# A change to a kernel

A Trainium2 kernel in raw Bass. Each change is traced through the code before it is run; then its result is given, and at the end why.

## The inputs

From the reference program:

~~~python
kernel_name = 'mk_flamingo_gated_d2_seqx_r4_423b48'
~~~

The reference program's inputs, by name, type and shape:

~~~text
x: float32 [8, 256, 512]
ctx_2048: float32 [8, 256, 512]
mask_BxS2_bk0: bool [8, 256]
g_xattn: float32 [2]
g_ffn: float32 [2]
L0_xattn_ssm_kernel: float32 [32, 512]
L0_xattn_D: float32 [32]
L0_ffn_w1: float32 [1408, 512]
L0_ffn_w2: float32 [1408, 512]
L0_ffn_w3: float32 [512, 1408]
L1_ffn_w1: float32 [2048, 512]
L1_ffn_w2: float32 [2048, 512]
L1_ffn_w3: float32 [512, 2048]
~~~

## The kernel

This version passes the check below. Parts that the changes do not touch are left out, as marked.

~~~python
from contextlib import ExitStack
import concourse.bass as bass
from concourse import mybir
ALU = mybir.AluOpType
ACT = mybir.ActivationFunctionType
F32 = mybir.dt.float32
BF16 = mybir.dt.bfloat16
FP16 = mybir.dt.float16
U8 = mybir.dt.uint8
AX = mybir.AxisListType
P = 128
MAGIC = 1.5 * 2.0 ** 23
QMAX = 127.0
TINY = 1e-5
LN_EPS = 1e-5
NEG = -1e30
USCALE = 256.0
GSIZE = 64
def at(v, off, dims):
    return bass.AP(v.tensor, v.offset + off, [v.ap[0]] + dims)
def flamingo_two_layers(nc, xc, cx, ctxt_in, ctx_in, mask, g_xattn, g_ffn, taps_in, dskip, a_w, b_w, out):
    NT = xc.shape[0]
    L = xc.shape[2]
    B, C = ctx_in.shape[0], ctx_in.shape[1]
    H = taps_in.shape[0]
    E = C // H
    LB = L // P
    HALVES = C // P
    FA = a_w.shape[2] // LB
    FB = b_w.shape[2] // LB
    JA, JB = FA // P, FB // P
    G = 2
    NP = 36
    EX = 12
    SLOTS = 40
    NKV = LB * G * B * NP
    NCX = LB * G * B * EX
    TAP = taps_in.shape[1]
    AW = LB * FA
    AC = AW // 4
    BCH = 1024
    NBC = 3 * LB * FB // BCH
    PERW = NBC // 3
    NCB = FB // 512
    NGX, NGH = L // GSIZE, FB // GSIZE
    SC = 1.0 / float(L) ** 0.5
    CA = [(0, 512), (512, 512), (1024, 384)]
    UPA = [(2, 3), (0, 1), (4, 5)]
    CONV_ORDER = (2, 3, 0, 1)
    assert L == 512 and C == 256 and E == 8 and B == 8 and NT == H // G == B * HALVES and FA == 1408 and FB == 2048
    with ExitStack() as ctx:
        def sb(name, shape, dt=F32):
            return ctx.enter_context(nc.sbuf_tensor(name, shape, dt))
        def sem(name):
            return ctx.enter_context(nc.semaphore(name))
# ... lines 56 to 80 left out
        R_A = 0
        R_C = 8448
        R_F = R_C + 8192
        R_B = R_F + 10240
        R_M = R_B + 12288
        SPACE = R_M + 4608
        arena = sb("phase_space", [P, SPACE])
        def view(off, shape, dt=F32):
            n = 1
            for s in shape:
                n *= s
            words = n if dt == F32 else n // 2
            v = arena[:, off:off + words]
            if dt != F32:
                v = v.bitcast(dt)
            if len(shape) == 1:
                return v
            names = "abcd"[:len(shape)]
            return v.rearrange(f"p ({' '.join(names)}) -> p {' '.join(names)}", **dict(zip(names, shape)))
        a_wT = [view(R_A, [LB, FA], BF16), view(R_A + AW // 2, [LB, FA], BF16), view(R_A + AW, [JA, L], BF16)]
        a_flat = [view(R_A + w * AW // 2, [AW], BF16) for w in range(3)]
        kp_sb = view(R_A, [TAP])[0:H, :]
        kv = [view(R_C + k * NKV, [LB, G, B * NP]) for k in range(2)]
        cx_sb = [view(R_C + 2 * NKV + k * NCX, [NCX]) for k in range(2)]
        ctxT = view(R_C, [B, LB, C])
        prod = [[view(R_F + (2 * k + hh) * 32 * SLOTS, [32 * SLOTS]) for hh in range(G)] for k in range(2)]
        toep = [view(R_C + 2 * NKV + 2 * NCX + k * G * L, [G, L]) for k in range(2)]
        w_in = [view(R_B + k * AW, [AW]) for k in range(2)]
        xh_c = [view(R_B + 2 * AW + k * L, [L]) for k in range(2)]
        q_ext = [view(off, [G, 384]) for off in (R_M, R_M + 768, R_F + 5120)]
        res = [view(R_M + 1536 + k * L, [LB, P]) for k in range(3)]
        rt = [view(R_M + 3072 + k * L, [L]) for k in range(2)]
        fa_h = [view(R_F + k * FA, [FA]) for k in range(2)]
        fa_ti = [view(R_F + 2816 + k * FA // 2, [FA], BF16) for k in range(2)]
        fa_hT = [view(R_F + 4224 + k * FA // 2, [JA, P], BF16) for k in range(2)]
        fa_s = [view(R_F + 5632 + k * 512, [512]) for k in range(2)]
        fa_xh = [view(R_F + 6656 + k * L, [L]) for k in range(2)]
        fa_q = [view(R_F + 7680 + k * L, [L]) for k in range(2)]
        fa_qi = [view(R_F + 8704 + k * L // 2, [L], BF16) for k in range(2)]
        fa_qT = [view(R_F + 9216 + k * L // 2, [LB, P], BF16) for k in range(4)]
        b_wT = [view(R_B, [LB, FB], FP16), view(R_B + LB * FB // 2, [LB, FB], FP16),
                view(R_B + LB * FB, [JB, L], FP16)]
        b_flat = view(R_B, [3 * LB * FB], FP16)
        b_in = [view(R_M + k * BCH, [BCH]) for k in range(2)]
        b_early = [view(R_B + AW + k * BCH, [BCH]) for k in range(2)]
        at_neg = view(R_M + 2048, [B, C])
        mask_u8 = view(R_M + 4096, [B * C // 2], BF16).bitcast(U8)
        at_xT = [view(R_A + k * L, [LB, P]) for k in range(2)]
        at_v = [view(R_A + 1024 + k * C, [C]) for k in range(4)]
        at_p = [view(R_A + 2048 + k * C, [C]) for k in range(4)]
        at_pT = [view(R_A + 3072 + k * C, [HALVES, P]) for k in range(2)]
        at_mem = [view(off, [HALVES, L]) for off in (R_A + 3584, R_A + 4608, R_F, R_F + 1024, R_F + 2048, R_F + 4096,
                                                     R_A + 6656, R_F + 3072)]
        at_xh = fa_xh
        fb_h = [view(R_F + k * FB, [FB]) for k in range(2)]
        fb_s = [view(R_F + 4096 + k * 512, [512]) for k in range(2)]
        fb_xh = [view(R_F + 5120 + k * L, [L]) for k in range(2)]
        fb_gx = [view(R_F + 6144 + k * 4 * NGX, [4, NGX]) for k in range(2)]
        fb_gh = [view(R_F + 6208 + k * 4 * NGH, [4, NGH]) for k in range(2)]
        fb_qT = [view(R_F + 7680 + k * L, [2, LB, P], FP16) for k in range(2)]
        fb_qp = [view(R_F + 8704 + k * L, [2, L], FP16) for k in range(2)]
        fb_q = [view(R_A + 5632 + k * L, [L]) for k in range(2)]
        fb_t = [view(R_C + k * FB, [FB]) for k in range(2)]
        fb_tp = [view(R_C + 4096 + k * FB, [2, FB], FP16) for k in range(2)]
        fb_hT = [view(R_A + k * FB, [2, JB, P], FP16) for k in range(2)]
        psum = ctx.enter_context(nc.psum_tensor("psum", [P, 8, 512], F32))
        def bank(i):
            return psum[:, i, :]
        def bank4(i):
            return psum[:, i, :].rearrange("p (k c) -> p k c", k=4)
        kpad = nc.dram_tensor("kpad", [H, TAP], F32, kind="Internal").ap()
        x2d = nc.dram_tensor("x_between", [HALVES, B, P, L], F32, kind="Internal").ap()
        out_t = out.rearrange("b (u p) l -> (b u) p l", p=P)
        s_gate = sem("gates_loaded")
        s_dk = sem("d_loaded")
        s_kin = sem("taps_loaded")
        s_dadd = sem("d_folded")
        s_dfirst = sem("d_first_loaded")
        s_tfix = sem("toeplitz_d_added")
        s_kpad = sem("taps_stored")
        s_id = sem("identity_zeroed")
        s_const = sem("constants_set")
        s_tanh = sem("gates_done")
        s_xl = [sem(f"x_loaded{i}") for i in range(NT)]
        s_cx = [sem(f"context_loaded{i}") for i in range(2)]
# ... lines 166 to 194 left out
        f_xT = [sem(f"a_x_transposed{i}") for i in range(4)]
        f_up = sem("a_up_done")
        f_si = sem("a_silu_done")
        f_h = sem("a_h_done")
# ... lines 199 to 201 left out
        f_hT = [sem(f"a_h_transposed{i}") for i in range(2)]
        f_dn = sem("a_down_done")
        f_r = sem("a_residual_done")
        f_st = [sem(f"x_stored{i}") for i in range(2)]
# ... lines 206 to 214 left out
        c_xt = sem("c_x_transposed")
        c_xe = sem("c_x_copied")
        c_sc = sem("scores_done")
        c_m = sem("mask_and_max_steps")
        c_ex = sem("exp_done")
# ... lines 220 to 248 left out
        LN_STEPS = (2, 3, 3, 3)
        def ln_sums(dve, stage, n):
            done = LN_STEPS[stage] * n
            nc.vector.bn_stats(ln_bn[:, stage, n % 2, :], x_sb[:, n, :]).then_inc(s_ln[stage], 1)
            dve.wait_ge(s_ln[stage], done + 1)
            nc.vector.bn_aggr(ln_ag[:, stage, n, :], ln_bn[:, stage, n % 2, :]).then_inc(s_ln[stage], 1)
            if stage > 0:
                dve.wait_ge(s_ln[stage], done + 2)
                nc.vector.tensor_scalar(ln_nm[:, stage, n:n + 1], ln_ag[:, stage, n, 0:1], -1.0, None, ALU.mult
                                        ).then_inc(s_ln[stage], 1)
        def ln_root(pool, stage, n):
            pool.wait_ge(s_ln[stage], LN_STEPS[stage] * (n + 1))
            nc.gpsimd.tensor_scalar(ln_ve[:, stage, n:n + 1], ln_ag[:, stage, n, 1:2], LN_EPS, 1.0, ALU.add, ALU.mult
                                    ).then_inc(s_rs[stage], 1)
            pool.wait_ge(s_rs[stage], 2 * n + 1)
            nc.gpsimd.tensor_tensor(ln_rs[:, stage, n:n + 1], ln_ve[:, stage, n:n + 1], neg_half[:, :], ALU.pow
                                    ).then_inc(s_rs[stage], 1)
        def ln_norm(pool, stage, n, dst, s_done):
            pool.wait_ge(s_rs[stage], 2 * n + 2)
            nc.gpsimd.tensor_scalar(dst, x_sb[:, n, :], ln_nm[:, stage, n:n + 1], ln_rs[:, stage, n:n + 1],
                                    ALU.add, ALU.mult).then_inc(s_done, 1)
        def spread(row, groups):
            return row.unsqueeze(2).to_broadcast([P, groups, GSIZE])
        def grouped(v):
            return v.rearrange("p (g c) -> p g c", c=GSIZE)
        ABS_STEP = {(w, j): s for w, s in ((0, 2), (1, 4), (2, 9)) for j, s in ((0, s), (1, s), (2, s + 1), (3, s + 1))}
        ABS_STEP[1, 2] = 4
        TOT_STEP = {4: 0, 6: 1, 11: 2}
        TERN_STEP = {(w, j): s for w, s in ((0, 5), (1, 7), (2, 12)) for j, s in ((0, s), (1, s), (2, s + 1), (3, s + 1))}
        NBF = 6
        B_ORDER = tuple(range(2 * PERW, 2 * PERW + NBF)) + tuple(range(2 * PERW)) + tuple(range(2 * PERW + NBF, NBC))
        B_STEP = {10: (0,), 11: (1, 2), 14: (3, 4), 15: (5,)}
        def chunk_of(v, j, size):
            return v[:, j * size:(j + 1) * size]
        with nc.Block() as block:
            @block.sync
            def _(sp):
                def load_context(n):
                    if n >= 2:
                        sp.wait_ge(s_kv, n)
                        sp.wait_ge(s_sq, n - 1)
                    sp.dma_start(cx_sb[n % 2], cx[n]).then_inc(s_cx[n % 2], 16)
                def load_x(n):
                    sp.dma_start(x_sb[:, n, :], xc[n]).then_inc(s_xl[n], 16)
                def load_toeplitz(n):
                    if n >= 2:
                        sp.wait_ge(s_y, 2 * n - 2)
                    if n == 2:
                        sp.wait_ge(s_kpad, 16)
                    rows = (kpad if n >= 2 else taps_in)[n * G:n * G + G, :]
                    sp.dma_start(toep[n % 2], bass.AP(rows.tensor, rows.offset, [[1, P], [TAP, G], [1, L]])
                                 ).then_inc(s_tp[n % 2], 16)
                def load_weight(w, j):
                    if w == 2:
                        sp.wait_ge(s_wr, 4)
                        sp.wait_ge(s_ws, 4)
                    sp.dma_start(chunk_of(w_in[w % 2], j, AC), a_w[w][:, j * AC:(j + 1) * AC]).then_inc(s_w[w][j], 16)
                def turn_x(t):
                    sp.wait_ge(f_qi, t + 1)
                    if t >= 4:
                        sp.wait_ge(f_up, 3 * (t - 4) + 3)
                    sp.dma_start_transpose(fa_qT[t % 4], fa_qi[t % 2]).then_inc(f_xT[t % 4], 16)
                def turn_hidden(t):
                    sp.wait_ge(f_ti, t + 1)
                    if t >= 2:
                        sp.wait_ge(f_dn, t - 1)
                    sp.dma_start_transpose(fa_hT[t % 2], fa_ti[t % 2]).then_inc(f_hT[t % 2], 16)
                def store_between(t):
                    sp.wait_ge(f_r, t + 1)
                    dst = x2d[t // B]
                    sp.dma_start(bass.AP(dst.tensor, dst.offset + (t % B) * 2 * E * L, [[P * L, B], [L, 2 * E], [1, L]]),
                                 x_sb[:, t, :]).then_inc(f_st[t // B], 16)
                def reload(i):
                    if i % B == 0:
                        sp.wait_ge(f_st[i // B], 16 * B)
                    sp.dma_start(x_sb[:, i, :], x2d[i // B, i % B]).then_inc(s_xl[i], 16)
# ... lines 325 to 336 left out
                def load_rows(b):
                    if b == 0:
                        sp.wait_ge(s_y, 2 * NT)
                    sp.dma_start(ctxT[:, b, :, :].rearrange("p l c -> p (l c)"), ctxt_in[b]).then_inc(c_ctx[b], 16)
                def load_memory(b):
                    if b == 0:
                        sp.wait_ge(f_up, 3 * NT)
                    if b == 2:
                        sp.wait_ge(f_r, NT)
                    sp.dma_start(at_mem[b], ctx_in[b].rearrange("(u p) l -> p u l", p=P)).then_inc(c_mem[b], 16)
# ... lines 347 to 372 left out
                for t in range(NT + 1):
# ... lines 374 to 381 left out
                    if t >= 3:
                        store_between(t - 3)
                    if t % 4 == 0 and t < NT:
                        load_rows(t // 4)
                    if t % 2 == 1 and t < NT - 1:
                        load_b(NBF + (t - 1) // 2)
                    if 12 <= t < NT:
# ... lines 389 to 408 left out
                def fb_turn_x(n):
                    k = n % 2
                    sp.wait_ge(g_hi, n + 1)
                    sp.wait_ge(g_lo, n + 1)
                    if n >= 2:
                        sp.wait_ge(g_up, n * NCB - NCB)
                    sp.dma_start_transpose(fb_qT[k].rearrange("p a k c -> p (a k) c"),
                                           fb_qp[k].rearrange("p a l -> p (a l)")).then_inc(g_xT[k], 16)
# ... lines 417 to 444 left out
            def _(pool):
                def pairs(n):
# ... lines 447 to 451 left out
                    kv_k = kv[k].rearrange("p l g c -> p (l g c)")
                    last = nc.gpsimd.tensor_tensor(at(kv_k, E, [[NP, rows], [E, 3], [1, E]]),
                                                   at(cx_sb[k], 0, [[EX, rows], [0, 3], [1, E]]),
                                                   at(cx_sb[k], 1, [[EX, rows], [1, 3], [1, E]]), ALU.mult)
                    if n == 0:
                        last.then_inc(s_kv, 1)
                        return
                    nc.gpsimd.tensor_tensor(at(kv_k, 32, [[NP, rows], [1, 4]]), at(cx_sb[k], 0, [[EX, rows], [1, 4]]),
                                            at(cx_sb[k], 4, [[EX, rows], [1, 4]]), ALU.mult).then_inc(s_kv, 1)
                def conv_offset(n):
                    pool.wait_ge(s_rs[0], 2 * n + 2)
                    nc.gpsimd.tensor_scalar(ln_off[:, n:n + 1], ln_ag[:, 0, n, 0:1], ln_rs[:, 0, n:n + 1], -1.0,
                                            ALU.mult, ALU.mult).then_inc(s_off, 1)
                def finish_heads(n, hh):
                    pool.wait_ge(s_fold2, 2 * n + hh + 1)
                    if n >= 3:
                        pool.wait_ge(s_rt, n - 2)
                    pr = prod[n % 2][hh]
                    dst = at(res[n % 3].rearrange("p l c -> p (l c)"), hh * E, [[2 * E, LB * B], [1, E]])
                    nc.gpsimd.tensor_tensor(dst, at(pr, 0, [[SLOTS, LB * B], [1, E]]), at(pr, E, [[SLOTS, LB * B], [1, E]]),
                                            ALU.add).then_inc(s_fold3, 1)
                    pool.wait_ge(s_fold3, 2 * n + hh + 1)
                    nc.gpsimd.tensor_tensor(dst, dst, at(pr, 32, [[SLOTS, LB * B], [1, E]]), ALU.add).then_inc(s_res, 1)
                def add_result(n):
                    pool.wait_ge(s_re, n + 1)
                    nc.gpsimd.tensor_tensor(x_sb[:, n, :], x_sb[:, n, :], rt[n % 2], ALU.add).then_inc(s_r0, 1)
                def a_norm(t):
                    ln_root(pool, 1, t)
                    if t >= 2:
                        pool.wait_ge(f_q, t - 1)
                    ln_norm(pool, 1, t, fa_xh[t % 2], f_xn)
                def a_integers_x(t):
                    pool.wait_ge(f_q, t + 1)
                    if t >= 2:
                        pool.wait_ge(f_xT[(t - 2) % 4], 16 * ((t - 2) // 4 + 1))
                    nc.gpsimd.tensor_scalar(fa_qi[t % 2], fa_q[t % 2], -MAGIC, 1.0, ALU.add, ALU.mult).then_inc(f_qi, 1)
                def a_integers_h(t):
                    pool.wait_ge(f_t, t + 1)
                    if t >= 2:
                        pool.wait_ge(f_hT[t % 2], 16 * (t // 2))
                    nc.gpsimd.tensor_scalar(fa_ti[t % 2], fa_h[t % 2], -MAGIC, 1.0, ALU.add, ALU.mult).then_inc(f_ti, 1)
                def c_norm(i):
                    ln_root(pool, 2, i)
                    if i >= 2:
                        pool.wait_ge(c_xt, i - 1)
                    else:
                        pool.wait_ge(f_q, NT)
                    ln_norm(pool, 2, i, at_xh[i % 2], c_xh)
                def b_norm(n):
                    ln_root(pool, 3, n)
                    if n >= 2:
                        pool.wait_ge(g_x, 8 * (n - 2) + 8)
                    ln_norm(pool, 3, n, fb_xh[n % 2], g_xn)
# ... lines 505 to 512 left out
                pool.wait_ge(s_const, 5)
                pairs(0)
                for n in range(3):
                    ln_root(pool, 0, n)
                    conv_offset(n)
                for n in range(NT):
                    if n + 1 < NT:
                        pairs(n + 1)
                    if n >= NT - 2:
                        a_integers_x(n + 2 - NT)
                    if n >= 1:
                        finish_heads(n - 1, 1)
                    if n + 3 < NT:
                        ln_root(pool, 0, n + 3)
                        conv_offset(n + 3)
                    if n >= 2:
                        add_result(n - 2)
                    if NT - 4 <= n < NT - 1:
                        a_norm(n + 4 - NT)
                    finish_heads(n, 0)
                for t in range(NT + 1):
                    if t == 1:
                        add_result(NT - 2)
                    if t == 2:
                        add_result(NT - 1)
                    if t >= 1:
                        a_integers_h(t - 1)
                    if t < NT - 2:
                        a_integers_x(t + 2)
                    if t < NT - 3:
                        a_norm(t + 3)
                    if t == 0:
                        finish_heads(NT - 1, 1)
                    if t == 4:
                        pool.wait_ge(c_mk, 16)
                        nc.gpsimd.tensor_scalar(at_neg, mask_u8.rearrange("p (b c) -> p b c", b=B), -1.0, -NEG,
                                                ALU.add, ALU.mult).then_inc(c_neg, 1)
                    if t >= NT - 2 and t < NT:
                        c_norm(t - (NT - 2))
                for i in range(NT):
                    if i + 2 < NT:
                        c_norm(i + 2)
                    if 6 <= i < 8:
                        b_norm(i - 6)
                    if 10 <= i < 12:
                        b_norm(i - 8)
                for n in range(NT - 1):
                    if n + 4 < NT:
                        b_norm(n + 4)
                    pool.wait_ge(g_r, n + 1)
                    pool.dma_start(out_t[(n % B) * HALVES + n // B], x_sb[:, n, :]).then_inc(g_st[n % 2], 16)
                for k in range(2):
                    pool.wait_ge(g_st[k], 16 * (NT // 2 - k))
                pool.wait_ge(f_st[1], 16 * (B + 1))
            @block.tensor
            def _(pe):
                def turn_q(n):
                    pe.wait_ge(s_xh, n + 1)
                    if n >= 2:
                        pe.wait_ge(s_qc, n)
                        pe.wait_ge(s_prod, 2 * n - 3)
                    for lb in range(LB):
                        last = nc.tensor.transpose(bank4(4 if n == 1 else 0)[:, lb, :], xh_c[n % 2][:, lb * P:lb * P + P], ident[:, :])
                    last.then_inc(s_xt, 1)
                def turn_result(n, to, freed):
                    pe.wait_ge(s_res, 2 * n + 2)
                    pe.wait_ge(s_prod, freed)
                    for lb in range(LB):
                        last = nc.tensor.transpose(bank4(to)[:, lb, :], res[n % 3][:, lb, :], ident[:, :])
                    last.then_inc(s_rt, 1)
                def conv_block(n, hh, lo):
                    for li in range(lo + 1):
                        last = nc.tensor.matmul(at(bank(4 * hh + lo), 0, [[64, B], [1, NP]]),
                                                toep[n % 2][:, hh, (lo - li) * P:(lo - li + 1) * P],
                                                kv[n % 2][:, li, hh, :], start=(li == 0), stop=(li == lo))
                    return last
                def first_conv():
                    pe.wait_ge(s_kv, 2)
                    pe.wait_ge(s_sq, 1)
# ... lines 592 to 604 left out
                def conv(n):
# ... lines 606 to 614 left out
                    for lo in CONV_ORDER:
                        if lo == 0 and n + 1 < NT:
                            pe.wait_ge(s_qc, n + 2)
                        last = conv_block(n, 0, lo)
                    last.then_inc(s_y, 1)
                    pe.wait_ge(s_prod, 2 * n)
                    if n >= 2:
                        turn_result(n - 2, 5, 2 * n)
                    if n in TOT_STEP:
                        w = TOT_STEP[n]
                        pe.wait_ge(s_red, w + 1)
                        nc.tensor.matmul(bank(4)[:, w:w + 1], ones[:, :], tot[:, w:w + 1], start=True, stop=True
                                         ).then_inc(s_tot, 1)
                    for lo in CONV_ORDER:
                        if n in TOT_STEP and lo == 0:
                            pe.wait_ge(s_mean, 2 * TOT_STEP[n] + 1)
                        if n >= 2 and lo == 1:
                            pe.wait_ge(s_re, n - 1)
                        last = conv_block(n, 1, lo)
                    last.then_inc(s_y, 1)
                def a_chunk(t, c):
                    c0, w = CA[c]
                    if t >= 1:
                        pe.wait_ge(f_h, 3 * (t - 1) + c + 1)
                    elif c == 2:
                        pe.wait_ge(s_prod, 2 * NT)
                    else:
                        pe.wait_ge(s_prod, 2 * NT - 1)
                    for part in range(2):
                        for kk in range(LB):
                            last = nc.tensor.matmul(bank(UPA[c][part])[:, 0:w], fa_qT[t % 4][:, kk, :],
                                                    a_wT[part][:, kk, c0:c0 + w],
                                                    start=(kk == 0), stop=(kk == LB - 1))
                    last.then_inc(f_up, 1)
                def a_down_product(t):
                    pe.wait_ge(f_hT[t % 2], 16 * (t // 2 + 1))
                    if t >= 2:
                        pe.wait_ge(f_r, t - 1)
                    else:
                        pe.wait_ge(s_re, NT - 1 + t)
                    for c in range(JA):
                        last = nc.tensor.matmul(bank(6 + t % 2), fa_hT[t % 2][:, c, :], a_wT[2][:, c, :],
                                                start=(c == 0), stop=(c == JA - 1))
                    last.then_inc(f_dn, 1)
                def c_turn_x(i):
                    pe.wait_ge(c_xh, i + 1)
                    if i >= 2:
                        pe.wait_ge(c_xe, i - 1)
                    else:
                        pe.wait_ge(f_h, 3 * NT - 1)
                    for lb in range(LB):
                        last = nc.tensor.transpose(bank4(i % 2)[:, lb, :], at_xh[i % 2][:, lb * P:lb * P + P], ident[:, :])
                    last.then_inc(c_xt, 1)
                def scores(i):
                    pe.wait_ge(c_xe, i + 1)
                    pe.wait_ge(c_ctx[i % B], 16)
                    if i >= 2:
                        pe.wait_ge(c_m, 2 * i - 3)
                    else:
                        pe.wait_ge(f_h, 3 * NT - 2)
                    for c in range(LB):
                        last = nc.tensor.matmul(bank(2 + i % 2)[:, 0:C], at_xT[i % 2][:, c, :], ctxT[:, i % B, c, :],
                                                start=(c == 0), stop=(c == LB - 1))
                    last.then_inc(c_sc, 1)
                def turn_p(i):
                    pe.wait_ge(c_ex, i + 1)
                    if i >= 1:
                        pe.wait_ge(c_pe, i)
                    else:
                        pe.wait_ge(f_h, 3 * NT)
                    for c in range(HALVES):
                        last = nc.tensor.transpose(bank4(4)[:, c, :], at_p[i % 4][:, c * P:c * P + P], ident[:, :])
                    last.then_inc(c_pt, 1)
                def readout(i):
                    pe.wait_ge(c_pe, i + 1)
                    pe.wait_ge(c_mem[i % B], 16)
                    if i >= 2:
                        pe.wait_ge(c_r, i - 1)
                    elif i == 1:
                        pe.wait_ge(f_r, NT - 1)
                    for c in range(HALVES):
                        last = nc.tensor.matmul(bank(5 + i % 2), at_pT[i % 2][:, c, :], at_mem[i % B][:, c, :],
                                                start=(c == 0), stop=(c == HALVES - 1))
                    last.then_inc(c_ro, 1)
                def b_chunk(n, c):
                    m = NCB * n + c
                    if m >= 3:
                        pe.wait_ge(g_h, m - 2)
                    elif m == 0:
                        pe.wait_ge(c_xe, NT)
                    elif m == 1:
                        pe.wait_ge(c_m, 2 * NT)
                    else:
                        pe.wait_ge(c_pe, NT)
                        pe.wait_ge(c_r, NT - 1)
                    for w in range(2):
                        for kk in range(2 * LB):
                            last = nc.tensor.matmul(bank(2 * (m % 3) + w), fb_qT[n % 2][:, kk % 2, kk // 2, :],
                                                    b_wT[w][:, kk // 2, c * 512:(c + 1) * 512],
                                                    start=(kk == 0), stop=(kk == 2 * LB - 1))
                    last.then_inc(g_up, 1)
                def b_down(n):
                    k = n % 2
                    if n >= 2:
                        pe.wait_ge(g_r, n - 1)
                    elif n == 0:
                        pe.wait_ge(c_r, NT)
                    else:
                        pe.wait_ge(t_fac, 2)
                    for half in range(2):
                        pe.wait_ge(h_T[k][half], 32 * (n // 2 + 1))
                        for c in range(half * JB // 2, (half + 1) * JB // 2):
                            for part in range(2):
                                last = nc.tensor.matmul(bank(6 + k), fb_hT[k][:, part, c, :], b_wT[2][:, c, :],
                                                        start=(c == 0 and part == 0), stop=(c == JB - 1 and part == 1))
                    last.then_inc(g_dn, 1)
                pe.wait_ge(s_const, 5)
                first_conv()
                for n in range(1, NT):
                    conv(n)
                for t in range(NT):
                    pe.wait_ge(f_xT[t % 4], 16 * (t // 4 + 1))
                    if t == 0:
                        pe.wait_ge(s_ws, 12)
                    a_chunk(t, 0)
                    a_chunk(t, 1)
                    a_chunk(t, 2)
                    if t >= 2:
                        a_down_product(t - 2)
                    if t < 2:
                        turn_result(NT - 2 + t, 6 + t, 2 * NT)
                c_turn_x(0)
                c_turn_x(1)
                for i in range(NT):
                    scores(i)
                    if i == 0:
                        a_down_product(NT - 2)
                    if i >= 1:
                        turn_p(i - 1)
                    if 1 <= i < NT - 1:
                        c_turn_x(i + 1)
                    if i == 1:
                        a_down_product(NT - 1)
                    if i >= 2:
                        readout(i - 2)
                    if i == NT - 2:
                        pe.wait_ge(t_red, 1)
                        pe.wait_ge(f_r, NT)
                        nc.tensor.matmul(bank(7)[:, 0:2], ones[:, :], tot[:, 4:6], start=True, stop=True).then_inc(t_tot, 1)
                pe.wait_ge(g_xT[0], 16)
                pe.wait_ge(s_bs, NBF + 2 * PERW)
                b_chunk(0, 0)
                turn_p(NT - 1)
                readout(NT - 2)
                b_chunk(0, 1)
                readout(NT - 1)
                for n in range(NT):
                    if n >= 1:
                        pe.wait_ge(g_xT[n % 2], 16 * (n // 2 + 1))
                    for c in range(2 if n == 0 else 0, NCB):
                        b_chunk(n, c)
                    if n == 2:
                        pe.wait_ge(s_bs, NBC)
                    if 2 <= n < NT - 2:
                        b_down(n - 2)
                    if n == 2:
                        pe.wait_ge(t_red, 2)
                        pe.wait_ge(t_fac, 1)
                        nc.tensor.matmul(bank(7)[:, 2:3], ones[:, :], tot[:, 6:7], start=True, stop=True).then_inc(t_tot, 1)
                for n in range(NT - 4, NT):
                    b_down(n)
            @block.scalar
            def _(act):
                def copy_q(n):
                    act.wait_ge(s_xt, n + 1)
                    if n >= 3:
                        act.wait_ge(s_fold, 2 * n - 4)
                    src = bank(4 if n == 1 else 0)
                    dst = q_ext[n % 3].rearrange("p g c -> p (g c)")
                    nc.scalar.activation(at(dst, 0, [[384, G], [EX, LB * B], [1, E]]),
                                         at(src, 0, [[E, G], [2 * E, LB * B], [1, E]]), ACT.Copy)
                    nc.scalar.activation(at(dst, E, [[384, G], [EX, LB * B], [1, 4]]),
                                         at(src, 0, [[E, G], [2 * E, LB * B], [1, 4]]), ACT.Copy).then_inc(s_qc, 1)
                def square(n):
                    act.wait_ge(s_cx[n % 2], 16 * (n // 2 + 1))
                    if n >= 2:
                        act.wait_ge(s_y, 2 * n - 2)
                    kv_k = kv[n % 2].rearrange("p l g c -> p (l g c)")
                    nc.scalar.activation(at(kv_k, 0, [[NP, LB * G * B], [1, E]]),
                                         at(cx_sb[n % 2], 0, [[EX, LB * G * B], [1, E]]), ACT.Square).then_inc(s_sq, 1)
                def norm_q(n):
                    act.wait_ge(s_off, n + 1)
                    if n >= 2:
                        act.wait_ge(s_xt, n - 1)
                    nc.scalar.activation(xh_c[n % 2], x_sb[:, n, :], ACT.Identity, bias=ln_off[:, n:n + 1],
                                         scale=ln_rs[:, 0, n:n + 1]).then_inc(s_xh, 1)
                def copy_result(n, bk):
                    act.wait_ge(s_rt, n + 1)
                    if n >= 2:
                        act.wait_ge(s_r0, n - 1)
                    nc.scalar.activation(rt[n % 2], bank(bk), ACT.Copy, scale=gates[:, 0:1]).then_inc(s_re, 1)
                def sum_weight(w, j):
                    act.wait_ge(s_w[w][j], 16)
                    nc.scalar.activation(chunk_of(a_flat[w], j, AC), chunk_of(w_in[w % 2], j, AC), ACT.Abs,
                                         accum_out=a_abs[:, w, j:j + 1]).then_inc(s_wa, 1)
                def ternary(w, j):
                    if j == 0:
                        act.wait_ge(s_mean, 2 * w + 2)
                    src = chunk_of(w_in[w % 2], j, AC)
                    nc.scalar.activation(src, src, ACT.Identity, bias=magic[:, 0:1], scale=a_inv[:, w:w + 1]
                                         ).then_inc(s_wr, 1)
                    act.wait_ge(s_wr, 4 * w + j + 1)
                    nc.scalar.activation(chunk_of(a_flat[w], j, AC), src, ACT.Sign, bias=magic[:, 1:2]).then_inc(s_ws, 1)
                def a_round_x(t):
                    act.wait_ge(f_xs, 4 * t + 3)
                    if t >= 2:
                        act.wait_ge(f_qi, t - 1)
                    nc.scalar.activation(fa_q[t % 2], fa_xh[t % 2], ACT.Identity, bias=magic[:, 0:1],
                                         scale=sm[:, t % 4, 2:3]).then_inc(f_q, 1)
                def a_silu(t, c):
                    w = CA[c][1]
                    m = 3 * t + c
                    act.wait_ge(f_up, m + 1)
                    if c == 0:
                        act.wait_ge(f_xs, 4 * t + 4)
                    if m >= 2:
                        act.wait_ge(f_h, m - 1)
                    nc.scalar.activation(fa_s[m % 2][:, 0:w], bank(UPA[c][0])[:, 0:w], ACT.Silu,
                                         scale=sm[:, t % 4, 3:4]).then_inc(f_si, 1)
                def a_round_h(t):
                    act.wait_ge(f_hs, 4 * t + 3)
                    nc.scalar.activation(fa_h[t % 2], fa_h[t % 2], ACT.Identity, bias=magic[:, 0:1],
                                         scale=sm[:, t % 4, 7:8]).then_inc(f_t, 1)
                def sign_b(q):
                    j, raw = B_ORDER[q], (b_early if q < NBF else b_in)[q % 2]
                    act.wait_ge(s_b[q % 2], 16 * (q // 2 + 1))
                    nc.scalar.activation(chunk_of(b_flat, j, BCH), raw, ACT.Sign).then_inc(s_bs, 1)
                    act.wait_ge(s_bs, q + 1)
                    nc.scalar.activation(raw, raw, ACT.Abs,
                                         accum_out=b_abs[:, j // PERW, j % PERW:j % PERW + 1]).then_inc(s_ba, 1)
                def c_copy_x(i):
                    act.wait_ge(c_xt, i + 1)
                    if i >= 2:
                        act.wait_ge(c_sc, i - 1)
                    else:
                        act.wait_ge(f_up, 3 * NT)
                    nc.scalar.activation(at_xT[i % 2], bank4(i % 2), ACT.Copy).then_inc(c_xe, 1)
                def softmax(i):
                    act.wait_ge(c_m, 2 * i + 2)
                    if i >= 4:
                        act.wait_ge(c_pt, i - 3)
                        act.wait_ge(c_ws, 2 * i - 6)
                    nc.scalar.activation(at_p[i % 4], at_v[i % 4], ACT.Exp, bias=asm[:, i % 4, 0:1],
                                         accum_out=asm[:, i % 4, 1:2]).then_inc(c_ex, 1)
                def copy_p(i):
                    act.wait_ge(c_pt, i + 1)
                    if i >= 2:
                        act.wait_ge(c_ro, i - 1)
                    nc.scalar.activation(at_pT[i % 2], bank4(4)[:, 0:HALVES, :], ACT.Copy).then_inc(c_pe, 1)
                def fb_round_x(n):
                    act.wait_ge(g_x, 8 * n + 8)
                    nc.scalar.activation(fb_q[n % 2], fb_q[n % 2], ACT.Identity, bias=magic[:, 0:1]).then_inc(g_q, 1)
                def fb_high_x(n):
                    act.wait_ge(g_u, n + 1)
                    if n >= 2:
                        act.wait_ge(g_xT[n % 2], 16 * (n // 2))
                    nc.scalar.activation(fb_qp[n % 2][:, 0, :], fb_q[n % 2], ACT.Copy).then_inc(g_hi, 1)
                act.dma_start(d_first[:, :], dskip[0:2 * G].rearrange("(a n) -> a n", a=1).to_broadcast([P, 2 * G])
                              ).then_inc(s_dfirst, 16)
                square(0)
                act.dma_start(kp_sb, taps_in).then_inc(s_kin, 16)
                act.dma_start(d_sb[:, :], dskip.rearrange("(h a) -> h a", a=1)).then_inc(s_dk, 16)
                act.dma_start(gates[:, 0:2], g_xattn.rearrange("(a n) -> a n", a=1).to_broadcast([P, 2])
                              ).then_inc(s_gate, 16)
                act.dma_start(gates[:, 2:4], g_ffn.rearrange("(a n) -> a n", a=1).to_broadcast([P, 2])
                              ).then_inc(s_gate, 16)
                norm_q(0)
                norm_q(1)
                copy_q(0)
                act.wait_ge(s_gate, 32)
                nc.scalar.activation(gates[:, :], gates[:, :], ACT.Tanh).then_inc(s_tanh, 1)
                act.wait_ge(s_tanh, 1)
                act.wait_ge(s_const, 5)
                for n in range(NT):
                    if n == 2:
                        act.wait_ge(s_kpad, 16)
                    if n + 1 < NT:
                        copy_q(n + 1)
                        square(n + 1)
                    if n + 2 < NT:
                        norm_q(n + 2)
                    if n >= 2:
                        copy_result(n - 2, 5)
                    for w in range(3):
                        for j in range(4):
                            if ABS_STEP[w, j] == n:
                                sum_weight(w, j)
                            if TERN_STEP[w, j] == n:
                                ternary(w, j)
                    if n >= NT - 3:
                        a_round_x(n + 3 - NT)
                    for q in B_STEP.get(n, ()):
                        sign_b(q)
                for t in range(NT):
                    a_silu(t, 0)
                    if t >= 1:
                        a_round_h(t - 1)
                    a_silu(t, 1)
                    if 1 <= t < NT - 2:
                        a_round_x(t + 2)
                    a_silu(t, 2)
                    if t < 2:
                        copy_result(NT - 2 + t, 6 + t)
                    if t % 2 == 1 and t >= 3:
                        sign_b(NBF + (t - 3) // 2)
                c_copy_x(0)
                c_copy_x(1)
                a_round_h(NT - 1)
                for i in range(NT):
                    if i >= 1:
                        copy_p(i - 1)
                    if 1 <= i < NT - 1:
                        c_copy_x(i + 1)
                    softmax(i)
                    if 9 <= i < 11:
                        fb_round_x(i - 9)
                    if 11 <= i < 13:
                        fb_high_x(i - 11)
                    if i == 14:
                        fb_round_x(2)
                    if 4 <= i < 15:
                        sign_b(i + 9)
                def fb_silu(n, c):
                    m = NCB * n + c
                    act.wait_ge(g_up, m + 1)
                    if c == 0:
                        act.wait_ge(g_us, n + 1)
                    if m >= 2:
                        act.wait_ge(g_h, m - 1)
                    nc.scalar.activation(fb_s[m % 2], bank(2 * (m % 3)), ACT.Silu, scale=fb_sm[:, n % 4, 2:3]
                                         ).then_inc(g_si, 1)
                def round_h(n, half):
                    act.wait_ge(h_x, n * 9 + 8 + half)
                    cols = fb_t[n % 2][:, half * FB // 2:(half + 1) * FB // 2]
                    nc.scalar.activation(cols, cols, ACT.Identity, bias=magic[:, 0:1]).then_inc(h_q, 1)
                def high_h(n, g):
                    act.wait_ge(h_u, n * 2 + g // 2 + 1)
                    if n >= 2 and g % 2 == 0:
                        act.wait_ge(h_T[n % 2][g // 2], 32 * (n // 2))
                    nc.scalar.activation(fb_tp[n % 2][:, 0, g * 512:(g + 1) * 512], fb_t[n % 2][:, g * 512:(g + 1) * 512],
                                         ACT.Copy).then_inc(h_hi, 1)
                copy_p(NT - 1)
                for n in range(NT):
                    if n == NT - 2:
                        fb_round_x(NT - 1)
                    for c in range(NCB):
                        if c > 0 or n not in (1, 2):
                            fb_silu(n, c)
                        if n == 0 and c == 0:
                            fb_high_x(2)
                        if c == 2 and 2 <= n < NT - 2:
                            fb_round_x(n + 1)
                            fb_high_x(n + 1)
                        if c == 0 and n == NT - 2:
                            fb_high_x(NT - 1)
                    for half in range(2):
# ... lines 981 to 986 left out
            def _(dve):
# ... lines 988 to 1006 left out
                def fold_heads(n, hh):
                    dve.wait_ge(s_prod, 2 * n + hh + 1)
                    pr = prod[n % 2][hh]
                    rows = LB * B
                    nc.vector.tensor_tensor(at(pr, 0, [[SLOTS, rows], [1, 16]]), at(pr, 0, [[SLOTS, rows], [1, 16]]),
                                            at(pr, 16, [[SLOTS, rows], [1, 16]]), ALU.add).then_inc(s_fold2, 1)
                def a_weight_mean(w):
                    dve.wait_ge(s_tot, w + 1)
                    nc.vector.tensor_scalar(a_mean[:, w:w + 1], bank(4)[:, w:w + 1], 1.0 / (FA * L), TINY,
                                            ALU.mult, ALU.max).then_inc(s_mean, 1)
                def a_stats(t):
                    dve.wait_ge(s_r0, t + 1)
                    ln_sums(dve, 1, t)
# ... lines 1020 to 1031 left out
                def a_product(t, c):
                    c0, w = CA[c]
                    m = 3 * t + c
                    dve.wait_ge(f_si, m + 1)
                    if t == 0 and c == 0:
                        dve.wait_ge(s_res, 2 * NT - 2)
                    if t == 1 and c == 0:
                        dve.wait_ge(s_res, 2 * NT)
                    if t >= 2 and c == 0:
                        dve.wait_ge(f_ti, t - 1)
                    nc.vector.scalar_tensor_tensor(fa_h[t % 2][:, c0:c0 + w], bank(UPA[c][1])[:, 0:w], sm[:, t % 4, 4:5],
                                                   fa_s[m % 2][:, 0:w], ALU.mult, ALU.mult).then_inc(f_h, 1)
                def a_scale_h(t):
# ... lines 1045 to 1054 left out
                def a_residual(t):
                    dve.wait_ge(f_dn, t + 1)
                    dve.wait_ge(f_hs, 4 * t + 4)
                    nc.vector.scalar_tensor_tensor(x_sb[:, t, :], bank(6 + t % 2), sm[:, t % 4, 8:9], x_sb[:, t, :],
                                                   ALU.mult, ALU.add).then_inc(f_r, 1)
                def c_stats(i):
                    dve.wait_ge(s_xl[i], 32)
                    ln_sums(dve, 2, i)
                def masked(i):
                    dve.wait_ge(c_sc, i + 1)
                    if i >= 4:
                        dve.wait_ge(c_ex, i - 3)
                    else:
                        dve.wait_ge(c_neg, 1)
                    nc.vector.scalar_tensor_tensor(at_v[i % 4], bank(2 + i % 2)[:, 0:C], SC, at_neg[:, i % B, :],
                                                   ALU.mult, ALU.add).then_inc(c_m, 1)
                    dve.wait_ge(c_m, 2 * i + 1)
                    nc.vector.tensor_reduce(asm[:, i % 4, 0:1], at_v[i % 4], AX.X, ALU.max, negate=True).then_inc(c_m, 1)
                def weight(i):
                    dve.wait_ge(c_ex, i + 1)
                    nc.vector.reciprocal(asm[:, i % 4, 2:3], asm[:, i % 4, 1:2]).then_inc(c_ws, 1)
                    dve.wait_ge(c_ws, 2 * i + 1)
                    nc.vector.tensor_tensor(asm[:, i % 4, 3:4], asm[:, i % 4, 2:3], valid[:, i % B:i % B + 1], ALU.mult
                                            ).then_inc(c_ws, 1)
                def c_residual(i):
                    dve.wait_ge(c_ws, 2 * i + 2)
                    dve.wait_ge(c_ro, i + 1)
                    nc.vector.scalar_tensor_tensor(x_sb[:, i, :], bank(5 + i % 2), asm[:, i % 4, 3:4], x_sb[:, i, :],
                                                   ALU.mult, ALU.add).then_inc(c_r, 1)
                def b_stats(i):
                    dve.wait_ge(c_r, i + 1)
                    ln_sums(dve, 3, i)
# ... lines 1087 to 1101 left out
                def fb_scale_x(n):
                    k = n % 2
                    dve.wait_ge(g_xn, n + 1)
                    group_scales(fb_xh[k], fb_gx[k], (fb_sm[:, n % 4, 0:1], fb_sm[:, n % 4, 1:2]), g_x, 8 * n)
                    if n >= 2:
                        dve.wait_ge(g_hi, n - 1)
                    nc.vector.tensor_tensor(grouped(fb_q[k]), grouped(fb_xh[k]), spread(fb_gx[k][:, 2, :], NGX), ALU.mult
                                            ).then_inc(g_x, 1)
                def fb_up_scales(n):
                    k = n % 4
                    nc.vector.tensor_scalar(fb_sm[:, k, 2:4], b_fac[:, 0:2], fb_sm[:, k, 0:1], None, ALU.mult
                                            ).then_inc(g_us, 1)
                def fb_deq_x(n):
                    k = n % 2
                    dve.wait_ge(g_q, n + 1)
                    dve.wait_ge(g_x, 8 * n + 7)
                    nc.vector.scalar_tensor_tensor(grouped(fb_q[k]), grouped(fb_q[k]), MAGIC,
                                                   spread(fb_gx[k][:, 3, :], NGX), ALU.subtract, ALU.mult
                                                   ).then_inc(g_u, 1)
                def fb_low_x(n):
                    dve.wait_ge(g_hi, n + 1)
                    nc.vector.tensor_tensor(fb_qp[n % 2][:, 1, :], fb_q[n % 2], fb_qp[n % 2][:, 0, :], ALU.subtract
                                            ).then_inc(g_lo, 1)
                def fb_product(n, c):
                    m = NCB * n + c
                    dve.wait_ge(g_si, m + 1)
                    nc.vector.scalar_tensor_tensor(fb_h[n % 2][:, c * 512:(c + 1) * 512], bank(2 * (m % 3) + 1),
                                                   fb_sm[:, n % 4, 3:4], fb_s[m % 2], ALU.mult, ALU.mult).then_inc(g_h, 1)
                def scale_h(n):
# ... lines 1131 to 1140 left out
                def deq_h(n, half):
                    k = n % 2
                    dve.wait_ge(h_q, n * 2 + half + 1)
                    cols, gr = slice(half * FB // 2, (half + 1) * FB // 2), slice(half * NGH // 2, (half + 1) * NGH // 2)
                    nc.vector.scalar_tensor_tensor(grouped(fb_t[k][:, cols]), grouped(fb_t[k][:, cols]), MAGIC,
                                                   spread(fb_gh[k][:, 3, gr], NGH // 2), ALU.subtract, ALU.mult
                                                   ).then_inc(h_u, 1)
                def low_h(n, g):
                    dve.wait_ge(h_hi, n * 4 + g + 1)
                    nc.vector.tensor_tensor(fb_tp[n % 2][:, 1, g * 512:(g + 1) * 512], fb_t[n % 2][:, g * 512:(g + 1) * 512],
                                            fb_tp[n % 2][:, 0, g * 512:(g + 1) * 512], ALU.subtract).then_inc(h_lo, 1)
                def b_residual(n):
                    nc.vector.tensor_tensor(fb_sm[:, n % 4, 6:7], fb_sm[:, n % 4, 4:5], b_fac[:, 2:3], ALU.mult
                                            ).then_inc(g_ds, 1)
                    dve.wait_ge(g_ds, n + 1)
                    dve.wait_ge(g_dn, n + 1)
                    nc.vector.scalar_tensor_tensor(x_sb[:, n, :], bank(6 + n % 2), fb_sm[:, n % 4, 6:7], x_sb[:, n, :],
                                                   ALU.mult, ALU.add).then_inc(g_r, 1)
                def fold_first_d(n):
                    dve.wait_ge(s_tp[n], 16)
                    for hh in range(G):
                        diag = toep[n][:, hh, 0:P]
                        nc.vector.scalar_tensor_tensor(diag, at(ident[:, :], P - 1, [[-1, P]]),
                                                       d_first[:, n * G + hh:n * G + hh + 1], diag, ALU.mult, ALU.add
                                                       ).then_inc(s_tfix, 1)
# ... lines 1166 to 1231 left out
                for i in range(NT):
# ... lines 1233 to 1258 left out
                    if i == NT - 1:
                        dve.wait_ge(t_tot, 1)
                        nc.vector.tensor_scalar(b_fac[:, 0:2], bank(7)[:, 0:2], 1.0 / (FB * L), 1.0 / (QMAX * USCALE),
                                                ALU.mult, ALU.mult).then_inc(t_fac, 1)
                        dve.wait_ge(t_fac, 1)
# ... lines 1264 to 1273 left out
                for n in range(NT):
# ... lines 1275 to 1278 left out
                    if n == 3:
                        dve.wait_ge(t_tot, 2)
                        nc.vector.tensor_scalar(b_fac[:, 2:3], bank(7)[:, 2:3], 1.0 / (FB * L), 1.0 / (QMAX * USCALE),
                                                ALU.mult, ALU.mult).then_inc(t_fac, 1)
                        dve.wait_ge(t_fac, 2)
# ... lines 1284 to 1317 left out
_INS = ["ctx_2048", "mask_BxS2_bk0", "g_xattn", "g_ffn"]
def kernel(**inputs):
# ... lines 1320 to 1323 left out
    B, C, L = x.shape
# ... lines 1325 to 1341 left out
    for name, a in laid.items():
        a = np.ascontiguousarray(a)
        arrays[f"in_{name}"] = a
        args.append(nc.dram_tensor(f"in_{name}", a.shape, mybir.dt.from_np(a.dtype), kind="ExternalInput").ap())
    args.append(nc.dram_tensor("out", x.shape, F32, kind="ExternalOutput").ap())
# ... lines 1347 to 1350 left out
~~~

## The check

Each version is built for the chip and then run in the instruction-level simulator with its race detector on. The run must end, and the outputs must be finite and agree with the reference within bounds. A version can fail by a data race, a semaphore race, a deadlock, NaN or inf, wrong values, a read of memory that it has not written, or a refusal by the build. The simulator fills memory that was never written with NaN and refuses most reads of bytes that still belong to an earlier tile. The race detector takes semaphore waits and drains, with what follows from them, as order. Queue order serves between TensorE's matmuls and transposes, except in the row-tile case below; on another engine it does not order a compute instruction's write after an earlier compute instruction's read, whatever the distance. It also counts as data races, when nothing orders them, two engines on one PSUM bank and 32-partition quadrant, reads included; two matmuls from different row tiles of one tiling mode into one bank and quadrant; and two Pool instructions in which different Q7 cores both read or both write the same 16 partitions, the cores being counted from each operand's start partition. A wait on an engine's compute instruction covers its earlier compute instructions. Most reads of SBUF or PSUM bytes last written under another tensor's name are refused, padding included.

## Change 1, to the kernel above

~~~diff
--- before.py
+++ after.py
@@ -125,7 +125,7 @@
         b_early = [view(R_B + AW + k * BCH, [BCH]) for k in range(2)]
         at_neg = view(R_M + 2048, [B, C])
         mask_u8 = view(R_M + 4096, [B * C // 2], BF16).bitcast(U8)
-        at_xT = [view(R_A + k * L, [LB, P]) for k in range(2)]
+        at_xT = [view(off, [LB, P]) for off in (R_A, R_A + L, R_A + 7680)]
         at_v = [view(R_A + 1024 + k * C, [C]) for k in range(4)]
         at_p = [view(R_A + 2048 + k * C, [C]) for k in range(4)]
         at_pT = [view(R_A + 3072 + k * C, [HALVES, P]) for k in range(2)]
@@ -547,11 +547,11 @@
                         pool.wait_ge(c_mk, 16)
                         nc.gpsimd.tensor_scalar(at_neg, mask_u8.rearrange("p (b c) -> p b c", b=B), -1.0, -NEG,
                                                 ALU.add, ALU.mult).then_inc(c_neg, 1)
-                    if t >= NT - 2 and t < NT:
+                    if t >= NT - 2:
                         c_norm(t - (NT - 2))
                 for i in range(NT):
-                    if i + 2 < NT:
-                        c_norm(i + 2)
+                    if i + 3 < NT:
+                        c_norm(i + 3)
                     if 6 <= i < 8:
                         b_norm(i - 6)
                     if 10 <= i < 12:
@@ -673,7 +673,7 @@
                     else:
                         pe.wait_ge(f_h, 3 * NT - 2)
                     for c in range(LB):
-                        last = nc.tensor.matmul(bank(2 + i % 2)[:, 0:C], at_xT[i % 2][:, c, :], ctxT[:, i % B, c, :],
+                        last = nc.tensor.matmul(bank(2 + i % 2)[:, 0:C], at_xT[i % 3][:, c, :], ctxT[:, i % B, c, :],
                                                 start=(c == 0), stop=(c == LB - 1))
                     last.then_inc(c_sc, 1)
                 def turn_p(i):
@@ -751,8 +751,8 @@
                         a_down_product(NT - 2)
                     if i >= 1:
                         turn_p(i - 1)
-                    if 1 <= i < NT - 1:
-                        c_turn_x(i + 1)
+                    if i < NT - 2:
+                        c_turn_x(i + 2)
                     if i == 1:
                         a_down_product(NT - 1)
                     if i >= 2:
@@ -854,11 +854,13 @@
                                          accum_out=b_abs[:, j // PERW, j % PERW:j % PERW + 1]).then_inc(s_ba, 1)
                 def c_copy_x(i):
                     act.wait_ge(c_xt, i + 1)
-                    if i >= 2:
-                        act.wait_ge(c_sc, i - 1)
+                    if i >= 3:
+                        act.wait_ge(c_sc, i - 2)
+                    elif i < 2:
+                        act.wait_ge(f_up, 3 * NT)
                     else:
-                        act.wait_ge(f_up, 3 * NT)
-                    nc.scalar.activation(at_xT[i % 2], bank4(i % 2), ACT.Copy).then_inc(c_xe, 1)
+                        act.wait_ge(f_dn, NT)
+                    nc.scalar.activation(at_xT[i % 3], bank4(i % 2), ACT.Copy).then_inc(c_xe, 1)
                 def softmax(i):
                     act.wait_ge(c_m, 2 * i + 2)
                     if i >= 4:
@@ -933,8 +935,8 @@
                 for i in range(NT):
                     if i >= 1:
                         copy_p(i - 1)
-                    if 1 <= i < NT - 1:
-                        c_copy_x(i + 1)
+                    if i < NT - 2:
+                        c_copy_x(i + 2)
                     softmax(i)
                     if 9 <= i < 11:
                         fb_round_x(i - 9)
~~~

### Trace

1. The hunks in order, with `NT` = 16.
 - `at_xT`: two slots become three, at words `R_A`, `R_A + 512` and `R_A + 7680`.
 - Pool: `c_norm(2)` moves to t = 16 of the first loop. The next loop runs `c_norm(i + 3)`. `at_xh`, `s_rs[2]`, `c_xh`.
 - PE `scores`: reads `at_xT[i % 3]`.
 - PE main loop: `c_turn_x(i + 2)` for i < 14. PSUM banks 0 and 1, `c_xt`.
 - ACT `c_copy_x`: i >= 3 waits `c_sc >= i - 2`, i < 2 waits `f_up`, i == 2 waits `f_dn >= NT`. The destination is `at_xT[i % 3]`.
 - ACT main loop: `c_copy_x(i + 2)` for i < 14, before `softmax(i)`.

2. Placement of the third slot. `AW` = 4 × 1408 = 5632 words. `a_wT[2]` is `view(R_A + AW, [JA, L], BF16)`, 11 × 512 / 2 = 2816 words, so 5632 to 8448. The new slot covers words 7680 to 8192, inside `a_wT[2]` and below `R_C` = 8448. The `at_mem` entry at `R_A + 6656` holds 1024 words and ends at 7680. `fb_q` covers 5632 to 6656, and `fb_hT` ends at 4096. No printed view of the attention or last phase meets the slot; only the down weights do. All are views of one tensor, `arena`, so no read under another name arises.

3. Is the slot free when `c_copy_x(2)` writes it? The readers are the matmuls in `a_down_product`, each ending with `last.then_inc(f_dn, 1)`. Sixteen of them give `f_dn` = 16, and the new wait `act.wait_ge(f_dn, NT)` asks for exactly 16. The memory order is closed by that wait. Whether the wait can be met depends on where PE issues the sixteenth product, which is taken up in step 7.

4. Slot reuse. `c_copy_x(3)` writes slot 0, last read by `scores(0)`, and waits `c_sc >= 1`. `c_copy_x(8)` writes slot 2, last read by `scores(5)`, and waits `c_sc >= 6`. `c_copy_x(15)` writes slot 0, read by `scores(12)`, and waits `c_sc >= 13`. Each count covers its reader. `scores(i)` waits `c_xe >= i + 1`, so its data is written before the read.

5. Pool order. Before, `c_norm(2)` opened the second loop directly after the first loop's t = 16 trip; now it ends that trip, after `a_integers_h(15)`. The position in the stream is unchanged. Later, i = 0 runs `c_norm(3)`, waiting `c_xt >= 2`, so `at_xh[1]` is released by `c_turn_x(1)`. i = 12 runs `c_norm(15)`, waiting `c_xt >= 14`. `b_norm(0)` at i = 6 now follows `c_norm(9)`, whose wait is `c_xt >= 8`. The DVE order of `c_stats` sits in lines left out and is not guessed at.

6. PSUM banks 0 and 1. `c_turn_x(2)` writes bank 0 after `c_xe >= 1`, when `c_copy_x(0)` has read it. `c_turn_x(3)` writes bank 1 after `c_xe >= 2`. Both order the writes behind the ACT reads. `c_turn_x(15)` comes at i = 13 and waits `c_xe >= 14`; `c_copy_x(13)` is issued in ACT trip 11, so no conflict shows there.

7. Can `f_dn` reach 16 while ACT waits? The PE stream after the sixteen `a_chunk` trips is as follows. Those trips issue `a_down_product(t - 2)` for t = 2 to 15, products 0 to 13, so `f_dn` = 14. Next come `c_turn_x(0)` and `c_turn_x(1)`. Trip i = 0 runs `scores(0)`, `a_down_product(14)` (`f_dn` = 15) and `c_turn_x(2)`. Trip i = 1 runs `scores(1)`, `turn_p(0)`, `c_turn_x(3)`, then `a_down_product(15)`. The sixteenth increment therefore stands behind `turn_p(0)`.

8. The gate of `turn_p(0)` is `pe.wait_ge(c_ex, i + 1)`, so `c_ex >= 1`. The only increment of `c_ex` in the printed code is in `softmax`. The ACT stream is `c_copy_x(0)`, `c_copy_x(1)`, `a_round_h(15)`, then trip i = 0: `copy_p` skipped, `c_copy_x(2)`, `softmax(0)`. `softmax(0)` stands behind `c_copy_x(2)`.

9. Joining these: ACT stops in `c_copy_x(2)` at `f_dn >= 16` with `f_dn` at most 15. PE stops in `turn_p(0)` at `c_ex >= 1` with `c_ex` = 0. Each awaited increment stands later in the other's own instruction stream. The Trainium skill's overview says each engine has its own instruction stream and program counter and synchronizes through semaphores, and its PSUM page says matmuls start and complete in program order. No reordering lifts `a_down_product(15)` above `turn_p(0)`.

10. Could another increment of `f_dn` or `c_ex` break the ring? `f_dn` is incremented only in `a_down_product` on PE, once per call. The left-out lines of PE are parts of `first_conv` and `conv`, which belong to the earlier phase. ACT's `softmax` and its loop are printed in full. In the code before the change, `c_copy_x(2)` was issued in trip i = 1 after `softmax(0)` and waited only on `c_sc >= 1`, which `scores(0)` gave. The ring is created by the new `f_dn` wait together with the earlier issue.

11. Does something fail before the stop? The accesses that precede it include `c_copy_x(0)` and `c_copy_x(1)` in their old slots behind `f_up >= 48`, `c_turn_x(2)` behind `c_xe >= 1`, and `c_norm(3)` behind `c_xt >= 2`. `c_norm(4)` needs `c_xt >= 3`, which `c_turn_x(2)` supplies before PE stalls. `at_xh[0]` is then released. None of these is unordered. The third slot is never written, so its contents cause no earlier fault.

12. Weighing: the slot addresses, the reuse counts and the PSUM order hold in the printed lines. The ring between ACT at `f_dn >= 16` and PE at `c_ex >= 1` occurs on every schedule, independent of data and timing. The forecast is that the run stops near the start of the attention loop with both engines waiting for ever.

Verdict before the run: it deadlocks (chance of passing: 2 in 100).

### Result

The version deadlocked.

~~~text
DeadlockException: Deadlock detected!
simulate(): machine quiescent with 14 timeline(s) still parked — deadlock:
  Core 0: ACT waits for PE, PE waits for ACT.
  Core 0: ACT is stuck at I-5297 (Activation, kernel.py:863): a_down_done (Sem187) is 15 and must be >= 16. PE I-2744 (Matmult, kernel.py:656) would add 1, but comes 19 instructions after I-2723, where PE is stuck.
  Core 0: PE is stuck at I-2723 (EventSemaphore, just before kernel.py:686): exp_done (Sem219) is 0 and must be >= 1. ACT I-5299 (Activation, kernel.py:869) would add 1, but comes 2 instructions after I-5297, where ACT is stuck; 15 more instructions would add to it.
  Core 0: SP is stuck at I-341 (DMACopy, kernel.py:319): a
~~~

## Trying a fix

Step 9 found this ring: ACT in `c_copy_x(2)` needs `a_down_done` 16 and sees 15, while PE in `turn_p(0)` needs `exp_done` 1. The copy must follow `softmax(i)`; `c_turn_x(3)` should likewise not precede product 15. The SP line is cut.

~~~diff
--- before.py
+++ after.py
@@ -752,10 +752,10 @@
                     if i >= 1:
                         turn_p(i - 1)
-                    if i < NT - 2:
-                        c_turn_x(i + 2)
                     if i == 1:
                         a_down_product(NT - 1)
                     if i >= 2:
                         readout(i - 2)
+                    if i < NT - 2:
+                        c_turn_x(i + 2)
                     if i == NT - 2:
                         pe.wait_ge(t_red, 1)
@@ -936,7 +936,7 @@
                     if i >= 1:
                         copy_p(i - 1)
+                    softmax(i)
                     if i < NT - 2:
                         c_copy_x(i + 2)
-                    softmax(i)
                     if 9 <= i < 11:
                         fb_round_x(i - 9)
~~~

`softmax(0)` now releases `turn_p(0)`, and PE reaches `a_down_product(15)` before it needs `c_turn_x(3)`, so `f_dn` can reach 16. Copies and turns stay two tiles ahead in three slots, with every wait kept. The left-out DVE order of `c_stats`, `weight` and the residuals remains the risk: statistics placed behind the next tile's `masked` would close another ring. The run already passed `c_turn_x(2)`, which speaks against that. Chance of passing: 82 in 100.

The patched version passed the check.

The run confirms that the stop is gone; the patched version was not run on a chip. It cures the fault and gives up the copy's place before `softmax(i)` and the turn's before `readout(i - 2)`. "must follow `softmax(i)`" is too wide: `c_copy_x(2)` alone waits on `f_dn`, so for this ring only i = 0 needs it. The ACT hunk breaks the reported ring, and no run tested it without the PE hunk. In the printed lines `c_turn_x(3)` before product 15 closes no ring; the PE hunk guards only against one through `c_stats(3)` on DVE, whose place is in left-out lines.

## Why change 1 failed

The deciding rule is the code's: each engine issues its stream in order, so a wait may not stand ahead of an increment that the awaited engine itself needs first. Before the change `c_copy_x(2)` came in trip i = 1, after `softmax(0)`, and had no `f_dn` wait. A chip would hang too (not run): the Trainium skill's hang page names unsatisfiable semaphore waits as a cause.

The trace in hindsight. The forecast of the trace was right, by the right cause; steps 7 to 9 decided it. Step 10 is false in "waited only on `c_sc >= 1`": the old `c_copy_x(2)` also waited `act.wait_ge(c_xt, i + 1)`, that is `c_xt >= 3`. The ring is unaffected. The result agrees with step 11: the stop is the failure reported, with no race before it. Step 5 left the position of `c_stats` open, in left-out lines; the patched version keeps the changed Pool order and passes, so that position closes no ring there. The pass also bears out steps 2 and 3: the third slot behind `f_dn >= 16` is sound once that wait can be met.

To carry over. When an instruction is issued earlier or gains a wait on another engine, find where the awaited increment is issued and check that nothing before it in that engine's stream needs, directly or through a third engine, an increment now standing behind the wait.
